# A change to a kernel

A Trainium2 kernel in raw Bass. Each change is traced through the code before it is run; then its result is given, and at the end why.

## The inputs

The reference program's inputs, by name, type and shape:

~~~text
x: float32 [128, 32, 512]
itok_B_0_23: int32 [128]
itok_B_0_7: int32 [128]
L0_cond_W: float32 [512, 512]
L0_cond_b: float32 [512]
L0_cond_lora_As: float32 [32, 512, 16]
L0_cond_lora_Bs: float32 [32, 16, 512]
L0_ffn_W_gate: float32 [1376, 512]
L0_ffn_W_up: float32 [1376, 512]
L0_ffn_W_down: float32 [512, 1376]
L1_cond_W: float32 [512, 512]
L1_cond_Wr: float32 [8, 512]
L1_cond_A: float32 [8, 16, 512]
L1_cond_B: float32 [8, 512, 16]
L1_ffn_W_base: float32 [512, 512]
L1_ffn_b_base: float32 [512]
L1_ffn_W_router: float32 [8, 512]
L1_ffn_A: float32 [8, 16, 512]
L1_ffn_B: float32 [8, 512, 16]
~~~

## The kernel

This version passes the check below. Parts that the changes do not touch are left out, as marked.

~~~python
import concourse.bass as bass
from concourse import mybir
F32 = mybir.dt.float32
F32R = mybir.dt.float32r
I32 = mybir.dt.int32
ALU = mybir.AluOpType
ACT = mybir.ActivationFunctionType
AXX = mybir.AxisListType.X
P = 128
TOK = 512
LANG_BIAS = 5.0
SCALING = 2.0
DMA = 16
def plain(ap):
    return ap.bitcast(F32)
def build(nc, x, slots, langs, w0, b0, ab_table, w_gate, w_up, w_down, wb1, rhs2, ra1, b2t, b1, out):
    NT, KC, _, _ = x.shape
    D = KC * P
    NF = w_gate.shape[0]
    NP = NF // 2
    NS = NT // 2
    n_batch = slots.shape[0] * slots.shape[1]
    SEQ = NT * TOK // n_batch
    R = 16
    GB = P // R
    GT = GB * SEQ
    NG = TOK // GT
    E = P // R
    LH = E + E * R
    TC = TOK // P
# ... lines 31 to 33 left out
    def region(nbytes):
        start = at[0]
        at[0] += (nbytes + 31) // 32 * 32
        return start
    def sb(name, shape, dt, offset):
        return nc.alloc_sbuf_tensor_at(name, [P] + list(shape), dt, offset=offset)
    W = 4
    ROW = TOK * W
    N_W = 12
    N_OP = 8
# ... lines 44 to 53 left out
    def within(start, nbytes):
        o[0], o[1] = start, start + nbytes
    def work(name, shape, dt):
        n = W
        for s in shape:
            n *= s
        h = sb(name, shape, dt, o[0])
        o[0] += (n + 31) // 32 * 32
        assert o[0] <= o[1], name
        return h
# ... lines 64 to 126 left out
    m2_hi = work("m2_hi", [KC + 1, D], F32R)
    m2_lo_at = o[0]
    m2_lo = work("m2_lo", [KC + 1, D], F32R)
    wb1_sb = sb("wb1", [KC + 1, D], F32, m2_lo_at)
    rhs2_sb = sb("rhs2", [KC, D + LH], F32, rhs2_lo_at)
    xt_hi = work("xt_hi", [KC, 2 * LH], F32R)
    xt_lo = work("xt_lo", [KC, 2 * LH], F32R)
    ra2 = work("ra2", [LH], F32)
# ... lines 135 to 168 left out
    before = work("before", [E, E], F32)
# ... lines 170 to 181 left out
    banks = [nc.alloc_psum_tensor(f"bank{i}", [P, TOK], F32) for i in range(8)]
    acc, ring = banks[:KC], banks[KC:]
    bank_a, bank_y, bank_w, bank_z = (banks[i::4] for i in range(4))
    c_dram = nc.dram_tensor("c_scratch", list(x.shape), F32, kind="Internal").ap()
    x2_dram = nc.dram_tensor("x2_scratch", list(x.shape), F32, kind="Internal").ap()
    wgu_dram = nc.dram_tensor("wgu_scratch", [NF, 8, P, 4 * P], F32, kind="Internal").ap()
    wd_dram = nc.dram_tensor("wd_scratch", [NP, 8, P, 4 * P], F32, kind="Internal").ap()
    ws_dram = nc.dram_tensor("ws_scratch", [2, P, 4 * P], F32, kind="Internal").ap()
    sem = nc.alloc_semaphore
# ... lines 191 to 218 left out
    pe_acc, pe_ring = sem("pe_acc"), sem("pe_ring")
    pe_slot = sem("pe_slot")
    ay_done, yz_done, p7s_done = sem("ay_done"), sem("yz_done"), sem("p7s_done")
    silu1_done, silu2_done = sem("silu1_done"), sem("silu2_done")
    gc21_done, gc22_done = sem("gc21_done"), sem("gc22_done")
    h1_done, h2_done = sem("h1_done"), sem("h2_done")
    day_done, dyz_done, dp7s_done, wx_done = (sem(f"{n}_done") for n in ("day", "dyz", "dp7s", "wx"))
    dp7x_done, dz22_done = sem("dp7x_done"), sem("dz22_done")
    out11_done, out12_done, out21_done, out22_done = (sem(f"out{n}_done") for n in (11, 12, 21, 22))
    x_hi, x_lo = sem("x_hi"), sem("x_lo")
    l_hi, l_lo = sem("l_hi"), sem("l_lo")
    w0_hi_done, w0_lo_done = sem("w0_hi_done"), sem("w0_lo_done")
    a_hi_done = sem("a_hi_done")
    b_hi_done, b_lo_done = sem("b_hi_done"), sem("b_lo_done")
    lh_hi_done, lh_lo_done = sem("lh_hi_done"), sem("lh_lo_done")
    c_closed, l_closed = sem("c_closed"), sem("l_closed")
    act_freed, dve_freed = sem("act_freed"), sem("dve_freed")
    fold_hi_done, fold_lo_done = sem("fold_hi_done"), sem("fold_lo_done")
    m2_eye_done, m2_hi_done, xt_hi_done = sem("m2_eye_done"), sem("m2_hi_done"), sem("xt_hi_done")
    rows_done = sem("rows_done")
    dve_chain = sem("dve_chain")
    diff_done, expo_done, picked_done = sem("diff_done"), sem("expo_done"), sem("picked_done")
    hg_done = [sem(f"hg_done{i}") for i in range(2)]
    hg1t_done, hgt_hi_done = sem("hg1t_done"), sem("hgt_hi_done")
    def nth(t, m=KC - 1):
        return t * KC + m + 1
    c_ring = [("a", 0, g, "dve") for g in range(NG)] + [("h", 0, 0, "dve")]
    c_ring += [("a", 1, g, "dve") for g in range(NG)]
    for t in range(NT):
        if 0 < t < NT - 1:
            c_ring += [("a", t + 1, g, "dve") for g in range(NG)]
        if t + 1 < NT:
            c_ring += [("h", t + 1, 0, "dve")]
    l_ring = []
    for i in range(KC + 1):
        l_ring += [("wide", i, 0, "dve"), ("slim", i, 0, "dve" if i < KC else "act")]
    l_ring += [("rx", 0, c, "act") for c in range(TC)] + [("rx", 1, c, "act") for c in range(TC)]
    l_ring += [("th", 0, 0, "dve"), ("rh", 0, 0, "dve"), ("rh", 0, 1, "dve"), ("th", 0, 1, "dve")]
    l_ring += [("th", 1, 0, "dve"), ("rh", 1, 0, "dve"), ("rh", 1, 1, "dve")]
    l_ring += [("rx", 2, c, "act") for c in range(TC)] + [("th", 1, 1, "dve")]
    for t in range(1, NT):
        if t + 1 < NT:
            l_ring += [("th", 0, t + 1, "dve"), ("rh", t + 1, 0, "dve"), ("rh", t + 1, 1, "dve")]
        if t + 2 < NT:
            l_ring += [("rx", t + 2, c, "act") for c in range(TC)]
        if t + 1 < NT:
            l_ring += [("th", 1, t + 1, "dve")]
    ring_order = c_ring + l_ring
    ring_at = {use[:3]: n for n, use in enumerate(ring_order)}
    freed_at = []
    n_freed = {"act": 0, "dve": 0}
    for use in ring_order:
        n_freed[use[3]] += 1
        freed_at.append((act_freed if use[3] == "act" else dve_freed, n_freed[use[3]]))
    ring_bank_at = [n % 4 for n in range(len(c_ring))] + [n % 4 for n in range(len(l_ring))]
    def ring_bank(*use):
        return ring[ring_bank_at[ring_at[use]]]
    def ring_full(*use):
        return ring_at[use] + 1
    def ring_freed(*use):
        return freed_at[ring_at[use]]
    hgt_turn = {use[1:3]: n + 1 for n, use in enumerate([u for u in l_ring if u[0] == "th"])}
# ... lines 281 to 287 left out
    IDENT, MASK, BEFORE, EXPERT = 3, 6, 8, 9
    W_ORDER = [1, 2, 4, 5, 6, 7, 3]
# ... lines 290 to 293 left out
    def d_due(t, m):
        n, q = len(d_steps) + 1, KC * t + m
        return range(n * q // d_points, n * (q + 1) // d_points) if q < d_points else range(0)
    def dt_stores(r):
        return len([n for n in range(len(d_steps)) if n % 4 == r])
    def pairs_of(g):
        return min(2, NP - 2 * g)
    ORDER = [1, 7, 6, 2, 5, 4, 3]
# ... lines 302 to 306 left out
    N_SLOT = len(slot_order)
    slot_at = {use: n for n, use in enumerate(slot_order)}
    N_G = 7 * NF
    LEAD = 10
    def w_moves(n):
        return n // N_W + 1
    def slot_n(s, *use):
        return N_SLOT * s + slot_at[use]
    D_ORDER = ORDER
    def op_n(s, i, p):
        return (len(D_ORDER) * s + D_ORDER.index(i)) * NP + p
    op_order = [(i, p) for i in D_ORDER for p in range(NP)]
    op_source = {1: h11, 6: h11, 2: h21, 7: h_t3, 5: h12, 4: h_t3, 3: h22}
    C_ORDER = [1, 2, 3, 7, 5, 6, 4]
    cop_source = {1: c11, 6: c11, 2: c21, 7: c_t3, 5: c12, 4: c21, 3: c22}
    def cop_n(s, q, i):
        return (2 * s + q) * 7 + C_ORDER.index(i) + 1
    cop_order = [(q, i) for q in range(2) for i in C_ORDER]
    def cop_due(t, m):
        part = {(NT - 2, 1): (0, 4), (NT - 2, 2): (4, 7), (NT - 1, 1): (7, 11), (NT - 1, 2): (11, 14)}.get((t, m), (0, 0))
        return cop_order[part[0]:part[1]]
    def l_slot(t):
        return t % 3
    def g_views(n):
        j, i = divmod(n, 7)
        i = ORDER[i]
        r = j % 2
        src = {1: wg_raw[r][:, 0:2, :], 2: wg_raw[r][:, 2:4, :], 4: wu_raw[r][:, 2:4, :],
               5: gs[r][0], 6: gs[r][1], 7: gs[r][2], 3: gs[r][3]}[i]
        hi, lo = (wring[n % N_W][:, half:half + 2 * P].rearrange("p (q c) -> p q c", q=2) for half in (0, 2 * P))
        return hi, lo, src[:, :, :]
    def d_views(n):
        if n == len(d_steps):
            src = wd_raw[n_groups % 2][:, 0, 0, :].rearrange("p (b c) -> p b c", b=2)
            return dt_[n % 4][:, :, 0, :], dt_[n % 4][:, :, 1, :], src
        g, i = d_steps[n]
        c, r = pairs_of(g), wd_raw[g % 2]
        src = {1: r[:, 0:c, 0, 0:2 * P], 2: r[:, 0:c, 1, 0:2 * P], 4: r[:, 0:c, 1, 2 * P:],
               5: ds[0][:, 0:c, :], 6: ds[1][:, 0:c, :], 7: ds[2][:, 0:c, :], 3: ds[3][:, 0:c, :]}[i]
        return dt_[n % 4][:, 0:c, 0, :], dt_[n % 4][:, 0:c, 1, :], src
    S_OF = {5: 1, 6: 2, 7: 3, 3: 4}
    fold_parts = [("wb1", i) for i in range(KC + 1)] + [("rhs2", k) for k in range(KC)]
    FOLD_BEHIND = dict(zip((20, 21, 25, 27, 28, 29, 30, 31, 33), fold_parts))
    def fold_views(which, i):
        if which == "wb1":
            return wb1_sb[:, i, :], m2_hi[:, i, :], m2_lo[:, i, :]
        return rhs2_sb[:, i, :], rhs2_hi[:, i, :], rhs2_lo[:, i, :]
    COP_BEHIND = dict(zip((11, 13, 14, 15, 16, 19, 20, 25, 27, 28, 29, 30, 31, 33), range(len(cop_order))))
    def sync_program(e):
        def load_x(t, ks=range(KC)):
            for k in ks:
                if k == 0 and t >= 2:
                    e.wait_ge(x_lo, nth(t - 2))
                e.dma_start(x_raw[t % 2][:, k, :], x[t, k]).then_inc(x_in[t % 2][k], DMA)
        def load_gate_up(j):
            if j >= 2:
                e.wait_ge(g_lo_done, 7 * (j - 1))
                e.wait_ge(gs_done, 4 * (j - 1))
            elif j == 0:
                e.wait_ge(x_lo, nth(NT - 2))
            e.dma_start(wg_raw[j % 2][:, :, :], w_gate[j]).then_inc(wg_in[j % 2], DMA)
            e.dma_start(wu_raw[j % 2][:, :, :], w_up[j]).then_inc(wu_in[j % 2], DMA)
        def store_gate_up(n):
            j, i = divmod(n, 7)
            e.wait_ge(g_lo_done, n + 1)
            e.dma_start(wgu_dram[j, ORDER[i]], plain(wring[n % N_W][:, :])).then_inc(w_moved[n % N_W], DMA)
        def load_c(s, q):
            if (s, q) != (0, 0):
                e.wait_ge(cop_lo_done, cop_n(s, q, C_ORDER[0]) - 1)
            for o_ in range(2):
                e.wait_ge(c_stored[o_], DMA * 2 * (2 * s + 2))
            e.dma_start(c11[:, :], c_dram[2 * s, q]).then_inc(cst_in[0], DMA)
            e.dma_start(c12[:, :], c_dram[2 * s + 1, q]).then_inc(cst_in[1], DMA)
            e.dma_start(c21[:, :], c_dram[2 * s, 2 + q]).then_inc(cst_in[2], DMA)
            e.dma_start(c22[:, :], c_dram[2 * s + 1, 2 + q]).then_inc(cst_in[3], DMA)
        def load_slot(n):
# ... lines 383 to 394 left out
            src = {"g": wgu_dram[a, b] if kind == "g" else None, "d": wd_dram[b, a] if kind == "d" else None,
                   "s": ws_dram[a] if kind == "s" else None}[kind]
            e.dma_start(plain(wring[n % N_W][:, :]), src).then_inc(w_moved[n % N_W], DMA)
        def load_down(g):
            if g >= 2:
                e.wait_ge(dt_lo_done, d_turn[g - 2, 3] + 1)
            if g < n_groups:
                n = pairs_of(g)
                src = w_down[4 * g * P:(4 * g + 2 * n) * P, :].rearrange("(r k p) d -> p r k d", r=n, k=2)
                e.dma_start(wd_raw[g % 2][:, 0:n, :, :], src).then_inc(wd_in[g % 2], DMA)
            else:
                e.dma_start(wd_raw[g % 2][:, 0, 0, :], w_down[2 * NP * P:NF * P, :]).then_inc(wd_in[g % 2], DMA)
        def store_down(n):
            e.wait_ge(dt_lo_done, n + 1)
            if n == len(d_steps):
                e.dma_start(ws_dram.rearrange("b p f -> p b f"),
                            plain(dt_[n % 4][:, :, :, :]).rearrange("p b h c -> p b (h c)")).then_inc(ws_stored, DMA)
                return
            g, i = d_steps[n]
            c = pairs_of(g)
            e.dma_start(wd_dram[2 * g:2 * g + c, i].rearrange("r p f -> p r f"),
                        plain(dt_[n % 4][:, 0:c, :, :]).rearrange("p r h c -> p r (h c)")).then_inc(dt_stored[n % 4], DMA)
        def extras(s, pos):
            if pos == slot_at["g", NF - 1, 1] and s + 1 < NS:
# ... lines 419 to 456 left out
        def load_unit(t):
            for n in ("c11", "c12", "c21", "c22"):
                for mp in range(2):
                    e.wait_ge(x2_stored[n, mp], DMA * (t // 2 + 1))
            if t in (1, 2):
                e.wait_ge(pe_slot, NS * N_SLOT)
            if t >= 3:
                e.wait_ge(l_closed, nth(t - 3))
                e.wait_ge(pe_acc, nth(NT + t - 3))
            for k in range(KC):
                e.dma_start(raw[l_slot(t)][:, k, :], x2_dram[t, k]).then_inc(raw_in[l_slot(t)][k], DMA)
# ... lines 468 to 509 left out
    def pool_program(e):
        def gather(t):
            for g in range(NG):
                col = NG * t + g
                if t > 0:
                    e.wait_ge(pe_ring, ring_full("a", t - 1, g))
                    e.wait_ge(b_lo_done, col - NG + 1)
                else:
                    e.wait_ge(rows_done, 1)
                e.indirect_dma_start(
                    out=ab[g][:, :], out_offset=None, in_=ab_table,
                    in_offset=bass.IndirectOffsetOnAxis(ap=row_i[:, col:col + 1], axis=0),
                ).then_inc(ab_in[g], DMA)
# ... lines 523 to 554 left out
        def t3_t1(s, p):
            n = NP * s + p
            e.wait_ge(h2_done, NF * s + 2 * p + 2)
            e.wait_ge(h1_done, NF * s + 2 * p + 2)
            if s > 0:
                e.wait_ge(op_lo_done, op_n(s - 1, 4, p) + 1)
            e.tensor_tensor(h_t3[p][:, :], h22[p][:, :], h12[p][:, :], ALU.subtract).then_inc(t3_done, 1)
            e.wait_ge(t3_done, n + 1)
            e.tensor_tensor(h12[p][:, :], h12[p][:, :], h11[p][:, :], ALU.subtract).then_inc(t1_done, 1)
        def t2(s, p):
            e.wait_ge(t1_done, NP * s + p + 1)
            e.wait_ge(op_lo_done, op_n(s, 1, p) + 1)
            e.tensor_tensor(h11[p][:, :], h22[p][:, :], h12[p][:, :], ALU.subtract).then_inc(t2_done, 1)
        def t4(s, p):
            e.wait_ge(t2_done, NP * s + p + 1)
            e.wait_ge(op_lo_done, op_n(s, 7, p) + 1)
            e.tensor_tensor(h_t3[p][:, :], h21[p][:, :], h11[p][:, :], ALU.subtract).then_inc(t4_done, 1)
# ... lines 572 to 618 left out
        e.wait_ge(ra1_in, DMA)
        e.tensor_copy(xt_hi[:, :, 0:LH], ra1_sb[:, :, :]).then_inc(pool_late_hi, 1)
        e.wait_ge(pool_late_hi, 1)
        e.tensor_tensor(xt_lo[:, :, 0:LH], ra1_sb[:, :, :], plain(xt_hi[:, :, 0:LH]),
# ... lines 623 to 625 left out
        e.wait_ge(pool_late_hi, 2)
        e.tensor_tensor(b2_lo[:, :], b2_raw[:, :], plain(b2_hi[:, :]), ALU.subtract).then_inc(pool_late, 1)
    def act_program(e):
        def split_x(t):
            for k in range(KC):
                e.wait_ge(x_in[t % 2][k], DMA * (t // 2 + 1))
                if k == 0 and t >= 2:
                    e.wait_ge(pe_acc, nth(t - 2))
                e.activation(xa_hi[t % 2][:, k, :], x_raw[t % 2][:, k, :], ACT.Copy).then_inc(x_hi, 1)
                if t == 0:
                    e.wait_ge(w0_in[k], DMA)
                    e.activation(w0_hi[:, k, :], w0_raw[:, k, :], ACT.Copy).then_inc(w0_hi_done, 1)
        def turn_a(t):
            for g in range(NG):
                e.wait_ge(pe_ring, ring_full("a", t, g))
                if t > 0:
                    e.wait_ge(pe_ring, ring_full("h", t - 1, 0))
                bank = ring_bank("a", t, g)
                e.activation(a_hi[:, g, :, :], bank[:, :].rearrange("p (k c) -> p k c", k=KC),
                             ACT.Copy).then_inc(a_hi_done, 1)
                e.wait_ge(ab_in[g], DMA * (t + 1))
                if t > 1:
                    e.wait_ge(pe_acc, nth(t - 2))
                e.activation(b_hi[t % 2][:, g, :], ab[g][:, D:2 * D], ACT.Copy).then_inc(b_hi_done, 1)
        def lora_in(t):
            e.wait_ge(dve_freed, ring_freed("h", t, 0)[1])
            if t > 1:
                e.wait_ge(pe_acc, nth(t - 2))
            e.activation(lh_hi[t % 2][:, :], h_masked[:, :], ACT.Copy).then_inc(lh_hi_done, 1)
        def close_c(t, m):
            e.wait_ge(pe_acc, nth(t, m))
            n = 2 * t + m // 2
            if n > 0:
                e.wait_ge(c_stored[m % 2], DMA * n)
            e.activation(c_out[m % 2][:, :], acc[m][:, :], ACT.Identity, bias=b0_sb[:, m:m + 1]).then_inc(c_closed, 1)
        def gate_up_hi(n):
            j, i = divmod(n, 7)
            i = ORDER[i]
            hi, _, src = g_views(n)
            if i in S_OF:
                e.wait_ge(gs_done, 4 * j + {7: 1, 5: 2, 6: 3, 3: 4}[i])
            else:
                e.wait_ge((wu_in if i == 4 else wg_in)[j % 2], DMA * (j // 2 + 1))
            if n >= N_W:
                e.wait_ge(pe_slot, n - N_W + 1)
                e.wait_ge(w_moved[n % N_W], DMA * w_moves(n - N_W))
            e.activation(hi, src, ACT.Copy).then_inc(g_hi_done, 1)
        def down_hi(n):
            hi, _, src = d_views(n)
# ... lines 675 to 682 left out
            if n >= 4:
                e.wait_ge(dt_stored[n % 4], DMA * (n // 4))
            e.activation(hi, src, ACT.Copy).then_inc(dt_hi_done, 1)
        def cop_split(s, q, i):
            n = 2 * s + q
# ... lines 688 to 695 left out
            else:
                e.wait_ge({4: c_t4_done, 5: c_t1_done, 6: c_t2_done, 7: c_t3_done}[i], n + 1)
            e.activation(cop_hi[i][:, q, :], cop_source[i][:, :], ACT.Copy).then_inc(cop_hi_done, 1)
        def op_split(s, i, p):
            n = op_n(s, i, p)
# ... lines 701 to 709 left out
            else:
                e.wait_ge({4: t4_done, 5: t1_done, 6: t2_done, 7: t3_done}[i], NP * s + p + 1)
            e.activation(op_hi[n % N_OP][:, :], op_source[i][p][:, :], ACT.Copy).then_inc(op_hi_done, 1)
        def begin_y(s, j):
            b, n = j % 2, NF * s + j
            e.wait_ge(pe_slot, slot_n(s, "g", j, 1) + 1)
            if j >= 2:
                e.wait_ge(gc21_done, n - 1)
            elif s > 0:
                e.wait_ge(out21_done, 2 * (s - 1) + b + 1)
            e.activation(bank_y[b][:, :], bank_a[b][:, :], ACT.Copy).then_inc(ay_done, 1)
        def copy_7(s, j):
            b, n = j % 2, NF * s + j
            e.wait_ge(pe_slot, slot_n(s, "g", j, 7) + 1)
            if n >= 2:
                e.wait_ge(h1_done, n - 1)
            e.activation(p7s[b][:, :], bank_w[b][:, :], ACT.Copy).then_inc(p7s_done, 1)
        def begin_z(s, j):
            b = j % 2
            e.wait_ge(pe_slot, slot_n(s, "g", j, 6) + 1)
            if j < 2 and s > 0:
                e.wait_ge(out12_done, 2 * (s - 1) + b + 1)
            e.activation(bank_z[b][:, :], bank_y[b][:, :], ACT.Copy).then_inc(yz_done, 1)
        def silu1(s, j):
            n = NF * s + j
            e.wait_ge(pe_slot, slot_n(s, "g", j, 2) + 1)
            if n >= 2:
                e.wait_ge(h1_done, n - 1)
            e.activation(s1[j % 2][:, :], bank_a[j % 2][:, :], ACT.Silu).then_inc(silu1_done, 1)
        def silu2(s, j):
            n = NF * s + j
            e.wait_ge(pe_slot, slot_n(s, "g", j, 3) + 1)
            if n >= 2:
                e.wait_ge(h2_done, n - 1)
            if s > 0 and j < 2:
                e.wait_ge(x2_stored["c12", j], DMA * s)
            e.activation(s2[j % 2][:, :], bank_z[j % 2][:, :], ACT.Silu).then_inc(silu2_done, 1)
        def h10_split(s, t):
            e.wait_ge(h1_done if t == 0 else h2_done, NF * (s + 1))
            if s > 0:
                e.wait_ge(pe_slot, slot_n(s - 1, "s", 0, 0) + 1)
            e.activation(h10_hi[t][:, :], (s1, s2)[t][0][:, :], ACT.Copy).then_inc(h10_hi_done, 1)
        def down_begin_y(s, mp):
            e.wait_ge(pe_slot, slot_n(s, "d", 1, NP - 1) + 1)
            e.wait_ge(gc21_done, NF * (s + 1))
            e.activation(bank_y[mp][:, :], bank_a[mp][:, :], ACT.Copy).then_inc(day_done, 1)
        def down_copy_7(s, mp):
            e.wait_ge(pe_slot, slot_n(s, "d", 7, NP - 1) + 1)
            e.wait_ge(h2_done, NF * (s + 1))
            e.activation(v[mp][:, :], bank_w[mp][:, :], ACT.Copy).then_inc(dp7s_done, 1)
        def down_begin_z(s, mp):
            e.wait_ge(pe_slot, slot_n(s, "d", 6, NP - 1) + 1)
            e.activation(bank_z[mp][:, :], bank_y[mp][:, :], ACT.Copy).then_inc(dyz_done, 1)
        def down_begin_w(s, mp):
            e.wait_ge(dp7x_done, 2 * s + mp + 1)
            e.wait_ge(x_second_in[mp], 2 * DMA * (s + 1))
            e.activation(bank_w[mp][:, :], s1[mp][:, :], ACT.Copy).then_inc(wx_done, 1)
        def fold_split(which, i):
            e.wait_ge(wb1_in if which == "wb1" else rhs2_in, DMA)
            first, hi, _ = fold_views(which, i)
            e.activation(hi, first, ACT.Copy).then_inc(fold_hi_done, 1)
        def weight_product(i):
            e.wait_ge(pe_ring, ring_full("slim", i, 0))
            if i < KC:
                e.wait_ge(m2_eye_done, i + 1)
            e.activation(m2_hi[:, i, :], ring_bank("wide", i, 0)[:, :], ACT.Copy).then_inc(m2_hi_done, 1)
            bank = ring_bank("slim", i, 0)
            if i < KC:
                e.activation(xt_hi[:, i, LH:2 * LH], bank[:, 0:LH], ACT.Copy).then_inc(xt_hi_done, 1)
            else:
                e.activation(ra2[:, :], bank[:, 0:LH], ACT.Copy).then_inc(act_freed, 1)
        def split_unit(t):
            s = l_slot(t)
            if t == 0:
                e.wait_ge(op_lo_done, NS * len(op_order))
            for k in range(KC):
                e.wait_ge(raw_in[s][k], DMA * (t // 3 + 1))
                if k == 0 and t >= 3:
                    e.wait_ge(pe_acc, nth(NT + t - 3))
                e.activation(act_hi[s][:, k, :], raw[s][:, k, :], ACT.Copy).then_inc(l_hi, 1)
        def route_x(t):
            for c in range(TC):
                e.wait_ge(pe_ring, ring_full("rx", t, c))
                if c == 0 and t >= 2:
                    e.wait_ge(hg_done[1], t - 1)
                e.activation(lx[t % 2][:, c, :], ring_bank("rx", t, c)[:, 0:2 * LH], ACT.Copy).then_inc(act_freed, 1)
        def router(i, t):
            e.wait_ge(diff_done, router_turn[i, t])
            if router_turn[i, t] > 1:
                e.wait_ge(picked_done, router_turn[i, t] - 1)
            e.activation(expo[:, :, :], diff[:, :, :], ACT.Exp).then_inc(expo_done, 1)
        def turn_h(i, t):
            e.wait_ge(pe_ring, ring_full("th", i, t))
            bank = ring_bank("th", i, t)
            if i == 0:
                if t > 0:
                    e.wait_ge(pe_ring, ring_full("rh", t - 1, 1))
                e.activation(hg1t[:, :], bank[:, :], ACT.Copy).then_inc(hg1t_done, 1)
                if t > 1:
                    e.wait_ge(pe_acc, nth(NT + t - 2))
            elif t > 0:
                e.wait_ge(pe_acc, nth(NT + t - 1))
            hi = hg1_hi[t % 2] if i == 0 else hg2_hi
            e.activation(hi[:, :], bank[:, :], ACT.Copy).then_inc(hgt_hi_done, 1)
        e.dma_start(slot_i[:, :], slots.unsqueeze(1).to_broadcast([GB, R, n_batch // GB])).then_inc(slots_in, DMA)
        split_x(0)
# ... lines 816 to 837 left out
        def make(s, j, k):
            if s == 0 and LEAD + 7 * j + k < N_G:
                gate_up_hi(LEAD + 7 * j + k)
# ... lines 841 to 878 left out
        def close_l(t, m):
            e.wait_ge(pe_acc, nth(NT + t, m))
            if t == 0:
                e.wait_ge(x2_stored["c11" if m < 2 else "c21", m % 2], DMA * NS)
            else:
                e.wait_ge(out_done[m], DMA * t)
            e.activation(res[m][:, :], acc[m][:, :], ACT.Identity, bias=b1_sb[:, m:m + 1]).then_inc(l_closed, 1)
# ... lines 886 to 920 left out
    def dve_program(e):
        links = [0]
        def linked(op):
            links[0] += 1
            return op.then_inc(dve_chain, 1)
# ... lines 926 to 938 left out
        def turn_a(t):
            for g in range(NG):
                e.wait_ge(a_hi_done, NG * t + g + 1)
                bank = ring_bank("a", t, g)
                e.tensor_tensor(a_lo[:, g, :, :], bank[:, :].rearrange("p (k c) -> p k c", k=KC),
                                plain(a_hi[:, g, :, :]), ALU.subtract).then_inc(dve_freed, 1)
                e.wait_ge(b_hi_done, NG * t + g + 1)
                e.tensor_tensor(b_lo[t % 2][:, g, :], ab[g][:, D:2 * D], plain(b_hi[t % 2][:, g, :]),
                                ALU.subtract).then_inc(b_lo_done, 1)
        def lora_in(t):
            e.wait_ge(pe_ring, ring_full("h", t, 0))
            if t == 0:
                e.wait_ge(pool_const, MASK)
# ... lines 952 to 954 left out
            e.scalar_tensor_tensor(
                out=h_masked[:, :].rearrange("p (g c) -> p g c", g=NG),
                in0=ring_bank("h", t, 0)[:, :].rearrange("p (g c) -> p g c", g=NG), scalar=SCALING,
                in1=own_batch[:, :].unsqueeze(1).to_broadcast([P, NG, GT]),
                op0=ALU.mult, op1=ALU.mult).then_inc(dve_freed, 1)
            e.wait_ge(lh_hi_done, t + 1)
            e.tensor_tensor(lh_lo[t % 2][:, :], h_masked[:, :], plain(lh_hi[t % 2][:, :]),
                            ALU.subtract).then_inc(lh_lo_done, 1)
        def gate_up_lo(n):
            e.wait_ge(g_hi_done, n + 1)
            hi, lo, src = g_views(n)
            e.tensor_tensor(lo, src, plain(hi), ALU.subtract).then_inc(g_lo_done, 1)
        def down_lo(n):
            e.wait_ge(dt_hi_done, n + 1)
            hi, lo, src = d_views(n)
            e.tensor_tensor(lo, src, plain(hi), ALU.subtract).then_inc(dt_lo_done, 1)
        def cop_rest(s, q, i):
            n = 2 * s + q
# ... lines 973 to 989 left out
        def op_rest(s, i, p):
            n = op_n(s, i, p)
            e.wait_ge(op_hi_done, n + 1)
            e.tensor_tensor(op_lo[n % N_OP][:, :], op_source[i][p][:, :], plain(op_hi[n % N_OP][:, :]),
                            ALU.subtract).then_inc(op_lo_done, 1)
        def h10_rest(s, t):
            e.wait_ge(h10_hi_done, 2 * s + t + 1)
            e.tensor_tensor(h10_lo[t][:, :], (s1, s2)[t][0][:, :], plain(h10_hi[t][:, :]),
                            ALU.subtract).then_inc(h10_lo_done, 1)
        def sum_c22(s, j):
            b = j % 2
            e.wait_ge(pe_slot, slot_n(s, "g", j, 5) + 1)
            e.wait_ge(p7s_done, NF * s + j + 1)
            if s > 0 and j < 2:
                e.wait_ge(x2_stored["c22", b], DMA * s)
            e.tensor_tensor(v[b][:, :], bank_z[b][:, :], p7s[b][:, :], ALU.add).then_inc(gc22_done, 1)
        def sum_c21(s, j):
            b = j % 2
            e.wait_ge(pe_slot, slot_n(s, "g", j, 4) + 1)
            e.tensor_tensor(p7s[b][:, :], bank_y[b][:, :], p7s[b][:, :], ALU.add).then_inc(gc21_done, 1)
        def product_1(s, j):
            b, n = j % 2, NF * s + j
            e.wait_ge(silu1_done, n + 1)
            e.wait_ge(gc21_done, n + 1)
            dst = s1[0] if j == NF - 1 else (h11, h21)[j % 2][j // 2]
            e.tensor_tensor(dst[:, :], s1[b][:, :], p7s[b][:, :], ALU.mult).then_inc(h1_done, 1)
        def product_2(s, j):
            b, n = j % 2, NF * s + j
            e.wait_ge(silu2_done, n + 1)
            e.wait_ge(gc22_done, n + 1)
            dst = s2[0] if j == NF - 1 else (h12, h22)[j % 2][j // 2]
            e.tensor_tensor(dst[:, :], s2[b][:, :], v[b][:, :], ALU.mult).then_inc(h2_done, 1)
        def down_7_residual(s, mp):
            e.wait_ge(pe_slot, slot_n(s, "d", 7, NP - 1) + 1)
            e.wait_ge(res_in[2 + mp], DMA * (s + 1))
            e.tensor_tensor(res[2 + mp][:, :], bank_w[mp][:, :], res[2 + mp][:, :], ALU.add).then_inc(dp7x_done, 1)
        def down_z22(s, mp):
            e.wait_ge(pe_slot, slot_n(s, "d", 5, NP - 1) + 1)
            e.wait_ge(dp7s_done, 2 * s + 2)
            e.tensor_tensor(v[mp][:, :], bank_z[mp][:, :], v[mp][:, :], ALU.add).then_inc(dz22_done, 1)
        def out21(s, mp):
            e.wait_ge(pe_slot, slot_n(s, "s", 1, 0) + 1)
            e.wait_ge(dp7x_done, 2 * s + mp + 1)
            e.tensor_tensor(res[2 + mp][:, :], bank_y[mp][:, :], res[2 + mp][:, :], ALU.add).then_inc(out21_done, 1)
        def out22(s, mp):
            e.wait_ge(pe_slot, slot_n(s, "s", 1, 0) + 1)
            e.wait_ge(dz22_done, 2 * s + mp + 1)
            e.tensor_tensor(v[mp][:, :], bank_w[mp][:, :], v[mp][:, :], ALU.add).then_inc(out22_done, 1)
        def out11(s, mp):
            e.wait_ge(pe_slot, slot_n(s, "s", 0, 0) + 1)
            e.wait_ge(res_in[mp], DMA * (s + 1))
            e.tensor_tensor(res[mp][:, :], bank_a[mp][:, :], res[mp][:, :], ALU.add).then_inc(out11_done, 1)
        def out12(s, mp):
            e.wait_ge(pe_slot, slot_n(s, "d", 3, NP - 1) + 1)
            e.wait_ge(x_second_in[mp], 2 * DMA * (s + 1))
            e.tensor_tensor(s2[mp][:, :], bank_z[mp][:, :], s2[mp][:, :], ALU.add).then_inc(out12_done, 1)
        def split_unit(t):
            s = l_slot(t)
            for k in range(KC):
                e.wait_ge(l_hi, nth(t, k))
                e.tensor_tensor(act_lo[s][:, k, :], raw[s][:, k, :], plain(act_hi[s][:, k, :]),
                                ALU.subtract).then_inc(l_lo, 1)
        def fold_rest(which, i):
            e.wait_ge(fold_hi_done, fold_parts.index((which, i)) + 1)
            first, hi, lo = fold_views(which, i)
            e.tensor_tensor(lo, first, plain(hi), ALU.subtract).then_inc(fold_lo_done, 1)
        def weight_product(i):
            if i < KC:
                e.wait_ge(pe_ring, ring_full("slim", i, 0))
                own = ring_bank("wide", i, 0)[:, i * P:(i + 1) * P]
                e.tensor_tensor(own, own, ident[:, :], ALU.add).then_inc(m2_eye_done, 1)
            e.wait_ge(m2_hi_done, i + 1)
            e.tensor_tensor(m2_lo[:, i, :], ring_bank("wide", i, 0)[:, :], plain(m2_hi[:, i, :]),
                            ALU.subtract).then_inc(dve_freed, 1)
            if i < KC:
                e.wait_ge(xt_hi_done, i + 1)
                e.tensor_tensor(xt_lo[:, i, LH:2 * LH], ring_bank("slim", i, 0)[:, 0:LH],
                                plain(xt_hi[:, i, LH:2 * LH]), ALU.subtract).then_inc(dve_freed, 1)
        def over(ap):
            return ap[:, :].unsqueeze(2).to_broadcast([P, TC, E])
        def router(i, t):
            mine = lx[t % 2][:, :, i * LH:(i + 1) * LH]
            if i == 0:
                e.wait_ge(act_freed, ring_freed("rx", t, TC - 1)[1])
            else:
                e.wait_ge(dve_freed, ring_freed("rh", t, 1)[1])
            e.wait_ge(dve_chain, links[0])
            if i == 0:
                linked(e.scalar_tensor_tensor(
                    out=logit[:, :, :], in0=lang_hot[:, TC * t:TC * t + TC, :], scalar=LANG_BIAS,
                    in1=mine[:, :, 0:E], op0=ALU.mult, op1=ALU.add))
                logits = logit[:, :, :]
                e.wait_ge(dve_chain, links[0])
            else:
                logits = mine[:, :, 0:E]
            linked(e.tensor_reduce(top[:, :], logits, AXX, ALU.max))
            e.wait_ge(dve_chain, links[0])
            if router_turn[i, t] > 1:
                e.wait_ge(expo_done, router_turn[i, t] - 1)
            e.tensor_tensor(diff[:, :, :], logits, over(top), ALU.subtract).then_inc(diff_done, 1)
            if i == 0:
                keys, weight = logits, expo[:, :, :]
            else:
                e.wait_ge(expo_done, router_turn[i, t])
                linked(e.tensor_reduce(z_sum[:, :], expo[:, :, :], AXX, ALU.add))
                e.wait_ge(dve_chain, links[0])
                linked(e.reciprocal(z_inv[:, :], z_sum[:, :]))
                e.wait_ge(dve_chain, links[0])
                linked(e.tensor_tensor(prob[:, :, :], expo[:, :, :], over(z_inv), ALU.mult))
                e.wait_ge(dve_chain, links[0])
                keys, weight = prob[:, :, :], prob[:, :, :]
            other = keys.unsqueeze(2).to_broadcast([P, TC, E, E])
            own = keys.unsqueeze(3).to_broadcast([P, TC, E, E])
            linked(e.tensor_tensor(greater[:, :, :, :], other, own, ALU.is_gt))
            linked(e.tensor_tensor(equal[:, :, :, :], other, own, ALU.is_equal))
            e.wait_ge(dve_chain, links[0])
            linked(e.tensor_tensor(equal[:, :, :, :], equal[:, :, :, :],
                                   before[:, :, :].unsqueeze(1).to_broadcast([P, TC, E, E]), ALU.mult))
            e.wait_ge(dve_chain, links[0])
            linked(e.tensor_tensor(greater[:, :, :, :], greater[:, :, :, :], equal[:, :, :, :], ALU.add))
            e.wait_ge(dve_chain, links[0])
            linked(e.tensor_reduce(rank[:, :, :], greater[:, :, :, :], AXX, ALU.add))
            e.wait_ge(dve_chain, links[0])
            e.wait_ge(expo_done, router_turn[i, t])
            e.scalar_tensor_tensor(out=picked[:, :, :], in0=rank[:, :, :], scalar=1.5, in1=weight,
                                   op0=ALU.is_lt, op1=ALU.mult).then_inc(picked_done, 1)
            e.wait_ge(picked_done, router_turn[i, t])
            linked(e.tensor_reduce(p_sum[:, :], picked[:, :, :], AXX, ALU.add))
            e.wait_ge(dve_chain, links[0])
            linked(e.reciprocal(p_inv[:, :], p_sum[:, :]))
            e.wait_ge(dve_chain, links[0])
            linked(e.scalar_tensor_tensor(out=gate[:, :, :], in0=picked[:, :, :], scalar=SCALING,
                                          in1=over(p_inv), op0=ALU.mult, op1=ALU.mult))
            e.wait_ge(dve_chain, links[0])
            if t > 0:
                e.wait_ge(pe_ring, ring_full("th", i, t - 1))
            e.tensor_tensor(
                hg[i][:, :, :, :], mine[:, :, E:LH].rearrange("p c (e r) -> p c e r", e=E),
                gate[:, :, :].unsqueeze(3).to_broadcast([P, TC, E, R]), ALU.mult).then_inc(hg_done[i], 1)
            e.wait_ge(hg_done[i], t + 1)
        def turn_h(i, t):
            e.wait_ge(hgt_hi_done, hgt_turn[i, t])
            hi, lo = (hg1_hi[t % 2], hg1_lo[t % 2]) if i == 0 else (hg2_hi, hg2_lo)
            e.tensor_tensor(lo[:, :], ring_bank("th", i, t)[:, :], plain(hi[:, :]),
                            ALU.subtract).then_inc(dve_freed, 1)
        def route_h(t):
            for half in range(2):
                e.wait_ge(pe_ring, ring_full("rh", t, half))
                part = lx[t % 2][:, 2 * half:2 * half + 2, LH:2 * LH]
                e.tensor_tensor(part, part, ring_bank("rh", t, half)[:, 0:2 * LH].rearrange("p (c n) -> p c n", c=2),
                                ALU.add).then_inc(dve_freed, 1)
        e.memset(plain(warm[:, :]), 0.0).then_inc(warm_done, 1)
        e.wait_ge(pool_const, 1)
        linked(e.tensor_single_scalar(r_i[:, :], part_i[:, :], R - 1, ALU.bitwise_and))
# ... lines 1144 to 1172 left out
        def make(s, j, ks):
            for k in ks:
                if s == 0 and LEAD + 7 * j + k < N_G:
                    gate_up_lo(LEAD + 7 * j + k)
# ... lines 1177 to 1241 left out
    def pe_program(e):
        def mm(out_ap, lhs, rhs, start, stop):
            return e.matmul(out_ap, lhs, rhs, start=start, stop=stop, skip_group_check=True)
        def mm3(out_ap, w_hi, w_lo, v_hi, v_lo, start, stop):
            mm(out_ap, w_hi, v_hi, start, False)
            mm(out_ap, w_hi, v_lo, False, False)
            return mm(out_ap, w_lo, v_hi, False, stop)
        def take_ring(*use):
            n = ring_at[use]
            first = len(c_ring)
            if n in range(first, first + 4):
                last_of_f = (out11_done, out21_done, out22_done, out12_done)[n - first]
                e.wait_ge(last_of_f, 2 * NS)
            elif n >= 4:
                e.wait_ge(*freed_at[n - 4])
            return ring_bank(*use)
        def turn_a(t):
            for g in range(NG):
                e.wait_ge(ab_in[g], DMA * (t + 1))
                if t == 0:
                    e.wait_ge(pool_const, IDENT)
                bank = take_ring("a", t, g)
                for k in range(KC):
                    done = e.transpose(bank[:, k * P:(k + 1) * P], ab[g][:, k * P:(k + 1) * P], ident[:, :])
                done.then_inc(pe_ring, 1)
        def lora_in(t):
            s = t % 2
            bank = take_ring("h", t, 0)
            for g in range(NG):
                e.wait_ge(*ring_freed("a", t, g))
                for k in range(KC):
                    if g == 0:
                        e.wait_ge(x_lo, nth(t, k))
                    tok = slice(g * GT, (g + 1) * GT)
                    done = mm3(bank[:, tok], a_hi[:, g, k, :], a_lo[:, g, k, :],
                               xa_hi[s][:, k, tok], xa_lo[s][:, k, tok], k == 0, k == KC - 1)
            done.then_inc(pe_ring, 1)
        def cond_base(t, m, k):
            mm3(acc[m][:, :], w0_hi[:, k, m * P:(m + 1) * P], w0_lo[:, k, m * P:(m + 1) * P],
                xa_hi[t % 2][:, k, :], xa_lo[t % 2][:, k, :], k == 0, False)
        def cond_lora(t, m):
            s = t % 2
            for g in range(NG):
                tok = slice(g * GT, (g + 1) * GT)
                done = mm3(acc[m][:, tok], b_hi[s][:, g, m * P:(m + 1) * P], b_lo[s][:, g, m * P:(m + 1) * P],
                           lh_hi[s][:, tok], lh_lo[s][:, tok], False, g == NG - 1)
            done.then_inc(pe_acc, 1)
        def take_slot(n):
            if n < N_G:
                e.wait_ge(g_lo_done, n + 1)
            else:
                e.wait_ge(w_moved[n % N_W], DMA * w_moves(n))
            return wring[n % N_W]
        BANK_OF = {1: bank_a, 2: bank_a, 7: bank_w, 6: bank_y, 4: bank_y, 5: bank_z, 3: bank_z}
        def gate_up(s, j, i):
# ... lines 1297 to 1300 left out
            if s == 0 and j == 1 and i == 1:
                e.wait_ge(*ring_freed("h", NT - 1, 0))
            if i == 1 and j >= 2:
                e.wait_ge(silu1_done, n - 1)
# ... lines 1305 to 1345 left out
            wt = take_slot(slot_n(s, "s", half, 0))
            e.wait_ge(h10_lo_done, 2 * s + 2)
            if half == 1:
                e.wait_ge(wx_done, 2 * s + 2)
            else:
                e.wait_ge(dz22_done, 2 * s + 2)
            for mp in range(2):
                w_hi, w_lo = wt[:, mp * P:(mp + 1) * P], wt[:, (2 + mp) * P:(3 + mp) * P]
                first, second = (bank_a, bank_z) if half == 0 else (bank_y, bank_w)
                mm3(first[mp][:, :], w_hi, w_lo, h10_hi[0][:, :], h10_lo[0][:, :], False, True)
                done = mm3(second[mp][:, :], w_hi, w_lo, h10_hi[1][:, :], h10_lo[1][:, :], False, True)
            done.then_inc(pe_slot, 1)
        def weight_product(i):
            if i == 0:
                e.wait_ge(fold_lo_done, len(fold_parts))
            wide, slim = take_ring("wide", i, 0), take_ring("slim", i, 0)
            for out_ap, cols in ((wide[:, :], slice(0, D)), (slim[:, 0:LH], slice(D, D + LH))):
                for k in range(KC):
                    part = slice(k * P, (k + 1) * P)
                    done = mm3(out_ap, m2_hi[:, i, part], m2_lo[:, i, part],
                               rhs2_hi[:, k, cols], rhs2_lo[:, k, cols], k == 0, k == KC - 1)
                done.then_inc(pe_ring, 1)
        def route_x(t):
            v = l_slot(t)
            e.wait_ge(l_lo, nth(t))
            if t == 0:
                e.wait_ge(pool_late, 1)
                e.wait_ge(*ring_freed("wide", KC, 0))
                e.wait_ge(*ring_freed("slim", KC - 1, 0))
            for c in range(TC):
                bank = take_ring("rx", t, c)
                tok = slice(c * P, (c + 1) * P)
                for k in range(KC):
                    done = mm3(bank[:, 0:2 * LH], act_hi[v][:, k, tok], act_lo[v][:, k, tok],
                               xt_hi[:, k, :], xt_lo[:, k, :], k == 0, k == KC - 1)
                done.then_inc(pe_ring, 1)
        def turn_h(i, t):
            bank = take_ring("th", i, t)
            e.wait_ge(hg_done[i], t + 1)
            flat = hg[i][:, :, :, :].rearrange("p c e r -> p c (e r)")
            for c in range(TC):
                done = e.transpose(bank[:, c * P:(c + 1) * P], flat[:, c, :], ident[:, :])
            done.then_inc(pe_ring, 1)
        def route_h(t):
            e.wait_ge(hg1t_done, t + 1)
            if t == 0:
                e.wait_ge(*ring_freed("slim", KC, 0))
            for half in range(2):
                bank = take_ring("rh", t, half)
                for c2 in range(2):
                    c = 2 * half + c2
                    done = mm(bank[:, c2 * LH:(c2 + 1) * LH], hg1t[:, c * P:(c + 1) * P], ra2[:, :], True, True)
                done.then_inc(pe_ring, 1)
        def out_base(t, m):
            v = l_slot(t)
            if t == 0:
                e.wait_ge((out11_done, out21_done, out22_done, out12_done)[m], 2 * NS)
            else:
                e.wait_ge(l_closed, nth(t - 1, m))
            if m == 0:
                e.wait_ge(l_lo, nth(t))
            cols = slice(m * P, (m + 1) * P)
            for k in range(KC):
                mm3(acc[m][:, :], m2_hi[:, k, cols], m2_lo[:, k, cols],
                    act_hi[v][:, k, :], act_lo[v][:, k, :], k == 0, False)
            if m == 0:
                e.wait_ge(*ring_freed("th", 0, t))
            mm3(acc[m][:, :], m2_hi[:, KC, cols], m2_lo[:, KC, cols],
                hg1_hi[t % 2][:, :], hg1_lo[t % 2][:, :], False, False)
        def out_close(t, m):
            if m == 0:
                e.wait_ge(*ring_freed("th", 1, t))
            cols = slice(m * P, (m + 1) * P)
            mm3(acc[m][:, :], b2_hi[:, cols], b2_lo[:, cols], hg2_hi[:, :], hg2_lo[:, :],
                False, True).then_inc(pe_acc, 1)
        e.wait_ge(warm_done, 1)
        for _ in range(9):
# ... lines 1423 to 1490 left out
        def _(e):
            sync_program(e)
        @block.gpsimd
        def _(e):
            pool_program(e)
        @block.scalar
        def _(e):
            act_program(e)
        @block.vector
        def _(e):
            dve_program(e)
        @block.tensor
        def _(e):
            pe_program(e)
def kernel(x, itok_B_0_23, itok_B_0_7, L0_cond_W, L0_cond_b, L0_cond_lora_As, L0_cond_lora_Bs,
# ... lines 1506 to 1510 left out
    def chunked(w):
        w = np.asarray(w)
        return w.reshape(-1, P, w.shape[1]).transpose(1, 0, 2)
    def padded(w):
        w = np.asarray(w)
        return np.concatenate([w, np.zeros((-w.shape[0] % P, w.shape[1]), w.dtype)])
    def by_chunk(w):
        return w.reshape(-1, P, w.shape[1] // P, P).transpose(0, 3, 2, 1)
    def by_part(w):
        return w.reshape(w.shape[0] // P, P, -1, P).transpose(1, 2, 0, 3).reshape(P, w.shape[1] // P, -1)
    x = np.asarray(x)
    B, S, D = x.shape
# ... lines 1523 to 1545 left out
    args = {k: nc.dram_tensor(f"in_{k}", v.shape, mybir.dt.from_np(v.dtype), kind="ExternalInput").ap()
            for k, v in arrays.items()}
    out = nc.dram_tensor("out", (n_tiles, D // P, P, TOK), F32, kind="ExternalOutput").ap()
# ... lines 1549 to 1553 left out
~~~

## The check

Each version is built for the chip and then run in the instruction-level simulator with its race detector on. The run must end, and the outputs must be finite and agree with the reference within bounds. A version can fail by a data race, a semaphore race, a deadlock, NaN or inf, wrong values, a read of memory that it has not written, or a refusal by the build. The simulator fills memory that was never written with NaN and refuses most reads of bytes that still belong to an earlier tile.

## Change 1, to the kernel above

~~~diff
--- before.py
+++ after.py
@@ -234,7 +234,7 @@
     c_closed, l_closed = sem("c_closed"), sem("l_closed")
     act_freed, dve_freed = sem("act_freed"), sem("dve_freed")
     fold_hi_done, fold_lo_done = sem("fold_hi_done"), sem("fold_lo_done")
-    m2_eye_done, m2_hi_done, xt_hi_done = sem("m2_eye_done"), sem("m2_hi_done"), sem("xt_hi_done")
+    m2_eye_done, m2_hi_done, xt_hi_done, xt_lo_done = (sem(f"{n}_done") for n in ("m2_eye", "m2_hi", "xt_hi", "xt_lo"))
     rows_done = sem("rows_done")
     dve_chain = sem("dve_chain")
     diff_done, expo_done, picked_done = sem("diff_done"), sem("expo_done"), sem("picked_done")
@@ -251,7 +251,7 @@
             c_ring += [("h", t + 1, 0, "dve")]
     l_ring = []
     for i in range(KC + 1):
-        l_ring += [("wide", i, 0, "dve"), ("slim", i, 0, "dve" if i < KC else "act")]
+        l_ring += [("right", i, 0, "dve"), ("left", i, 0, "dve")]
     l_ring += [("rx", 0, c, "act") for c in range(TC)] + [("rx", 1, c, "act") for c in range(TC)]
     l_ring += [("th", 0, 0, "dve"), ("rh", 0, 0, "dve"), ("rh", 0, 1, "dve"), ("th", 0, 1, "dve")]
     l_ring += [("th", 1, 0, "dve"), ("rh", 1, 0, "dve"), ("rh", 1, 1, "dve")]
@@ -345,6 +345,11 @@
                5: ds[0][:, 0:c, :], 6: ds[1][:, 0:c, :], 7: ds[2][:, 0:c, :], 3: ds[3][:, 0:c, :]}[i]
         return dt_[n % 4][:, 0:c, 0, :], dt_[n % 4][:, 0:c, 1, :], src
     S_OF = {5: 1, 6: 2, 7: 3, 3: 4}
+    CUT = 3 * P
+    def eye_at(i):
+        if i == KC:
+            return None, None
+        return ("left", i * P) if (i + 1) * P <= CUT else ("right", i * P - CUT)
     fold_parts = [("wb1", i) for i in range(KC + 1)] + [("rhs2", k) for k in range(KC)]
     FOLD_BEHIND = dict(zip((20, 21, 25, 27, 28, 29, 30, 31, 33), fold_parts))
     def fold_views(which, i):
@@ -769,15 +774,17 @@
             first, hi, _ = fold_views(which, i)
             e.activation(hi, first, ACT.Copy).then_inc(fold_hi_done, 1)
         def weight_product(i):
-            e.wait_ge(pe_ring, ring_full("slim", i, 0))
-            if i < KC:
+            left, right = ring_bank("left", i, 0), ring_bank("right", i, 0)
+            own = xt_hi[:, i, LH:2 * LH] if i < KC else ra2[:, :]
+            e.wait_ge(pe_ring, ring_full("right", i, 0))
+            e.activation(own, right[:, D - CUT:D - CUT + LH], ACT.Copy).then_inc(xt_hi_done, 1)
+            e.wait_ge(pe_ring, ring_full("left", i, 0))
+            if eye_at(i)[0] == "right":
                 e.wait_ge(m2_eye_done, i + 1)
-            e.activation(m2_hi[:, i, :], ring_bank("wide", i, 0)[:, :], ACT.Copy).then_inc(m2_hi_done, 1)
-            bank = ring_bank("slim", i, 0)
-            if i < KC:
-                e.activation(xt_hi[:, i, LH:2 * LH], bank[:, 0:LH], ACT.Copy).then_inc(xt_hi_done, 1)
-            else:
-                e.activation(ra2[:, :], bank[:, 0:LH], ACT.Copy).then_inc(act_freed, 1)
+            e.activation(m2_hi[:, i, CUT:D], right[:, 0:D - CUT], ACT.Copy).then_inc(m2_hi_done, 1)
+            if eye_at(i)[0] == "left":
+                e.wait_ge(m2_eye_done, i + 1)
+            e.activation(m2_hi[:, i, 0:CUT], left[:, 0:CUT], ACT.Copy).then_inc(m2_hi_done, 1)
         def split_unit(t):
             s = l_slot(t)
             if t == 0:
@@ -1055,16 +1062,22 @@
             e.tensor_tensor(lo, first, plain(hi), ALU.subtract).then_inc(fold_lo_done, 1)
         def weight_product(i):
             if i < KC:
-                e.wait_ge(pe_ring, ring_full("slim", i, 0))
-                own = ring_bank("wide", i, 0)[:, i * P:(i + 1) * P]
+                side, at_col = eye_at(i)
+                e.wait_ge(pe_ring, ring_full(side, i, 0))
+                if side == "right":
+                    e.wait_ge(xt_hi_done, i + 1)
+                own = ring_bank(side, i, 0)[:, at_col:at_col + P]
                 e.tensor_tensor(own, own, ident[:, :], ALU.add).then_inc(m2_eye_done, 1)
-            e.wait_ge(m2_hi_done, i + 1)
-            e.tensor_tensor(m2_lo[:, i, :], ring_bank("wide", i, 0)[:, :], plain(m2_hi[:, i, :]),
+            left, right = ring_bank("left", i, 0), ring_bank("right", i, 0)
+            e.wait_ge(m2_hi_done, 2 * i + 1)
+            if i < KC:
+                e.tensor_tensor(xt_lo[:, i, LH:2 * LH], right[:, D - CUT:D - CUT + LH],
+                                plain(xt_hi[:, i, LH:2 * LH]), ALU.subtract).then_inc(xt_lo_done, 1)
+            e.tensor_tensor(m2_lo[:, i, CUT:D], right[:, 0:D - CUT], plain(m2_hi[:, i, CUT:D]),
                             ALU.subtract).then_inc(dve_freed, 1)
-            if i < KC:
-                e.wait_ge(xt_hi_done, i + 1)
-                e.tensor_tensor(xt_lo[:, i, LH:2 * LH], ring_bank("slim", i, 0)[:, 0:LH],
-                                plain(xt_hi[:, i, LH:2 * LH]), ALU.subtract).then_inc(dve_freed, 1)
+            e.wait_ge(m2_hi_done, 2 * i + 2)
+            e.tensor_tensor(m2_lo[:, i, 0:CUT], left[:, 0:CUT], plain(m2_hi[:, i, 0:CUT]),
+                            ALU.subtract).then_inc(dve_freed, 1)
         def over(ap):
             return ap[:, :].unsqueeze(2).to_broadcast([P, TC, E])
         def router(i, t):
@@ -1358,8 +1371,8 @@
         def weight_product(i):
             if i == 0:
                 e.wait_ge(fold_lo_done, len(fold_parts))
-            wide, slim = take_ring("wide", i, 0), take_ring("slim", i, 0)
-            for out_ap, cols in ((wide[:, :], slice(0, D)), (slim[:, 0:LH], slice(D, D + LH))):
+            right, left = take_ring("right", i, 0), take_ring("left", i, 0)
+            for out_ap, cols in ((right[:, 0:D - CUT + LH], slice(CUT, D + LH)), (left[:, 0:CUT], slice(0, CUT))):
                 for k in range(KC):
                     part = slice(k * P, (k + 1) * P)
                     done = mm3(out_ap, m2_hi[:, i, part], m2_lo[:, i, part],
@@ -1370,8 +1383,7 @@
             e.wait_ge(l_lo, nth(t))
             if t == 0:
                 e.wait_ge(pool_late, 1)
-                e.wait_ge(*ring_freed("wide", KC, 0))
-                e.wait_ge(*ring_freed("slim", KC - 1, 0))
+                e.wait_ge(xt_lo_done, KC)
             for c in range(TC):
                 bank = take_ring("rx", t, c)
                 tok = slice(c * P, (c + 1) * P)
@@ -1389,7 +1401,7 @@
         def route_h(t):
             e.wait_ge(hg1t_done, t + 1)
             if t == 0:
-                e.wait_ge(*ring_freed("slim", KC, 0))
+                e.wait_ge(*ring_freed("left", KC, 0))
             for half in range(2):
                 bank = take_ring("rh", t, half)
                 for c2 in range(2):
@@ -1404,6 +1416,8 @@
                 e.wait_ge(l_closed, nth(t - 1, m))
             if m == 0:
                 e.wait_ge(l_lo, nth(t))
+            if t == 0 and m == 0:
+                e.wait_ge(*ring_freed("left", KC, 0))
             cols = slice(m * P, (m + 1) * P)
             for k in range(KC):
                 mm3(acc[m][:, :], m2_hi[:, k, cols], m2_lo[:, k, cols],
~~~

### Trace

1. Hunks in the diff's order.
- Semaphores: `xt_lo_done` is added. The generator keeps the names `m2_eye_done`, `m2_hi_done` and `xt_hi_done`.
- `l_ring`: the pair wide/slim becomes right/left, and every entry is freed on "dve". The last slim was freed on "act" before.
- `CUT` and `eye_at` are new helpers.
- ACT `weight_product`: `xt_hi` or `ra2` comes first from the right bank, then `m2_hi` in two parts.
- DVE `weight_product`: eye add, `xt_lo`, and two `m2_lo` parts.
- PE `weight_product`: new output widths and a new order.
- PE `route_x`: two ring waits become `xt_lo_done`. `route_h` waits on left KC. `out_base` gets a new wait.

2. Shapes. `ring = banks[KC:]` is used modulo 4 with eight banks, so KC = 4 and D = 512. R = 16 gives E = 8 and LH = 136. CUT = 384. The right output is `right[:, 0:D - CUT + LH]`, 264 columns, from rhs2 columns 384 to 647. The left output is 384 columns, from 0 to 383. Both stay under the 512 fp32 of one bank. In right, columns 0 to 127 are product columns 384 to 511, and 128 to 263 are the LH part. The reader takes `right[:, D - CUT:D - CUT + LH]` = 128:264, and `m2_hi[:, i, CUT:D]` takes 0:128. All match.

3. Can the start flag of one product damage the other? Right and left have separate banks. In each, k = 0 starts and k = 3 stops over one column range. The Trainium skill's PSUM page says `first_mm` clears the bits of its own bank only. No damage.

4. Ring order. l_ring indices: right0 0, left0 1, right1 2, left1 3, right2 4, up to left4 9. Banks are the index modulo 4. PE takes right then left and increments `pe_ring` after right, then after left, so `ring_full` agrees with the counts. Indices 0 to 3 wait on the `out..._done` semaphores at 2 * NS. Index 4 waits for the freeing of right0, and index 8 for that of right2. DVE increments `dve_freed` after the right `m2_lo`, then after the left one: two per i, in list order, ten in all. `xt_lo` no longer increments it. ACT makes no `act_freed` increment here, and the table counts none; the first rx is then count 1, matching the first `route_x` copy.

5. The product is in place: PE reads `m2_hi[:, i, part]` while ACT will overwrite that row. Does the split let ACT write too early? ACT waits `ring_full("right", i, 0)` before only `xt_hi`/`ra2`, which PE does not read in this phase. It then waits `ring_full("left", i, 0)` before either `m2_hi` write. Left is issued last, and matmuls complete in program order, so all reads of row i are over. DVE writes `m2_lo` after `m2_hi_done` 2i+1, hence after the same wait.

6. Trip i = 0. `eye_at(0)` = ("left", 0). DVE waits left full and adds ident into left[0:128], while ACT may read right: different banks. ACT sets `m2_hi_done` to 1 from right, then waits `m2_eye_done` 1 before reading left. DVE waits 1, reads right for `xt_lo` and `m2_lo`, and waits 2 before reading left. ACT's right reads precede its count 1, and its left read precedes count 2, so no bank has two engines at once. DVE's reread of its own eye write passes through ACT's wait, so the same-engine read-after-write is covered.

7. Trip i = 2: left column 256, ending at 384 = CUT, inside left. The waits are 5 and 6, by the same pattern.

8. Trip i = 3: (3+1)*128 = 512 > 384, so ("right", 0). DVE waits right full and `xt_hi_done` 4. ACT has made exactly four such increments after its i = 3 copy, so its read of right is over before DVE writes there. PE may be writing left, another bank. ACT waits `m2_eye_done` 4 before reading right[0:128]. DVE then waits 7 and 8. Is there a cycle? ACT's `xt_hi` copy needs only PE, the eye add needs only that copy, and `m2_hi` needs the eye add. None.

9. Trip i = 4: `eye_at` gives None, so no eye wait; the DVE block is under `if i < KC`. ACT writes `ra2`, then counts 9 and 10. DVE waits 9 and 10 and frees right4 and left4.

10. For i < 3 DVE reads `xt_hi` after `m2_hi_done` 2i+1, not after `xt_hi_done`. Is the write complete? The `xt_hi` copy is the earlier ACT instruction. The Trainium skill's ScalarE queue statement is strict FIFO, and engine-attached updates fire on completion. It does not spell out completion order between two ACT instructions as it does for matmuls. Printed code uses a related chain on PE: `split_x` waits only `pe_acc` before overwriting `xa_hi`, which `lora_in` read under `pe_ring`. For ACT a strict in-order pipeline makes the later count cover the earlier one; a small doubt stays here. The same link covers `ra2` and the freeing of right for i < 3 and i = 4.

11. Reuse by rx. rx(0,0) is index 10, bank 2, and waits index 6, right3. rx(0,1) waits left3, rx(0,2) right4, rx(0,3) left4. Each DVE increment follows ACT's reads of that bank, and DVE's `xt_lo` read precedes the right increment in its in-order queue.

12. `route_x(0)` reads `xt_hi` and `xt_lo` for all k. The `LH:2 * LH` parts need four `xt_lo` writes: `xt_lo_done` KC = 4 is reached at i = 3, and each depends on its `xt_hi`. The `0:LH` parts come under `pool_late`. The old wait on wide KC also protected `m2_hi` and `m2_lo`. `route_x` does not read those; `out_base` does, and gets `ring_freed("left", KC, 0)` at t = 0, m = 0, the last of the ten `dve_freed` increments. Row 4 is included. Later m follow on the same queue.

13. `route_h(0)` reads `ra2` after left KC freed, which follows count 10 and so the `ra2` copy. It also waits `hg1t_done`.

14. Operand rules. Each DVE subtraction has one PSUM input and one SBUF input; the eye add reads one PSUM and `ident`. ACT writes SBUF. Slices are fp32-aligned and outputs are 4-byte. No SBUF is allocated. One semaphore is added; the total depends partly on omitted lines.

15. Omitted lines: the main sequences of ACT, DVE and PE are left out, so where `weight_product` and `out_base` are called cannot be read. Since the waits left in `route_x` are weaker than before and the `out_base` wait needs only the DVE `weight_product` work, no new circular need shows.

16. Weighing. Counts, banks and columns agree on every trip, and the in-place overwrite stays behind left full. The riskiest new access is DVE's eye add into right at i = 3 beside ACT's LH copy; `e.wait_ge(xt_hi_done, i + 1)` closes it. The early `route_x` is closed by `e.wait_ge(xt_lo_done, KC)` and the new `out_base` wait. What doubt remains is ACT completion order across two semaphores. The forecast is a pass.

Verdict before the run: it passes the check (chance of passing: 88 in 100).

### Result

The version passed the check. It also gave the right result on a Trainium2 chip.

## Why change 1 passed

A near version failed with a data race:

~~~text
PsumBankConflict: PSUM bank conflict (core 0): Activation READ(bank5) and the earlier DVE READ(bank5) both use PSUM bank 5, partitions 0-31, and nothing orders them: the earlier instruction is DVE instruction #665 and engine Activation is only synchronized with DVE instructions through #664.
Prior Instruction I-6043 : DVE TensorTensor wait:S[xt_hi_done]>=1 out=[dt.float32r@xt_lo_192_set+136:[[1088, 128], [1, 136]]] in=[dt.float32@bank5_set+128:[[512, 128], [1, 136]], dt.float32@xt_hi_191_set+136:[[1088, 128], [1, 136]]] op=AluOpType.subtract  update:S[xt_lo_done]++1
[cut]
~~~

From that version to this one (the hunks that bear on the fault; 4 others are left out):

~~~diff
--- before.py
+++ after.py
@@ -347,4 +347,8 @@
     S_OF = {5: 1, 6: 2, 7: 3, 3: 4}
     CUT = 3 * P
+    def eye_at(i):
+        if i == KC:
+            return None, None
+        return ("left", i * P) if (i + 1) * P <= CUT else ("right", i * P - CUT)
     fold_parts = [("wb1", i) for i in range(KC + 1)] + [("rhs2", k) for k in range(KC)]
     FOLD_BEHIND = dict(zip((20, 21, 25, 27, 28, 29, 30, 31, 33), fold_parts))
@@ -771,12 +775,15 @@
             e.activation(hi, first, ACT.Copy).then_inc(fold_hi_done, 1)
         def weight_product(i):
-            e.wait_ge(pe_ring, ring_full("slim", i, 0))
-            left, right = ring_bank("wide", i, 0), ring_bank("slim", i, 0)
+            left, right = ring_bank("left", i, 0), ring_bank("right", i, 0)
             own = xt_hi[:, i, LH:2 * LH] if i < KC else ra2[:, :]
+            e.wait_ge(pe_ring, ring_full("right", i, 0))
             e.activation(own, right[:, D - CUT:D - CUT + LH], ACT.Copy).then_inc(xt_hi_done, 1)
-            if i < KC:
+            e.wait_ge(pe_ring, ring_full("left", i, 0))
+            if eye_at(i)[0] == "right":
+                e.wait_ge(m2_eye_done, i + 1)
+            e.activation(m2_hi[:, i, CUT:D], right[:, 0:D - CUT], ACT.Copy).then_inc(m2_hi_done, 1)
+            if eye_at(i)[0] == "left":
                 e.wait_ge(m2_eye_done, i + 1)
             e.activation(m2_hi[:, i, 0:CUT], left[:, 0:CUT], ACT.Copy).then_inc(m2_hi_done, 1)
-            e.activation(m2_hi[:, i, CUT:D], right[:, 0:D - CUT], ACT.Copy).then_inc(m2_hi_done, 1)
         def split_unit(t):
             s = l_slot(t)
@@ -1056,18 +1063,19 @@
         def weight_product(i):
             if i < KC:
-                side, at_col = ("wide", i * P) if (i + 1) * P <= CUT else ("slim", i * P - CUT)
+                side, at_col = eye_at(i)
                 e.wait_ge(pe_ring, ring_full(side, i, 0))
+                if side == "right":
+                    e.wait_ge(xt_hi_done, i + 1)
                 own = ring_bank(side, i, 0)[:, at_col:at_col + P]
                 e.tensor_tensor(own, own, ident[:, :], ALU.add).then_inc(m2_eye_done, 1)
-            left, right = ring_bank("wide", i, 0), ring_bank("slim", i, 0)
-            e.wait_ge(xt_hi_done, i + 1)
+            left, right = ring_bank("left", i, 0), ring_bank("right", i, 0)
+            e.wait_ge(m2_hi_done, 2 * i + 1)
             if i < KC:
                 e.tensor_tensor(xt_lo[:, i, LH:2 * LH], right[:, D - CUT:D - CUT + LH],
                                 plain(xt_hi[:, i, LH:2 * LH]), ALU.subtract).then_inc(xt_lo_done, 1)
-            e.wait_ge(m2_hi_done, 2 * i + 1)
-            e.tensor_tensor(m2_lo[:, i, 0:CUT], left[:, 0:CUT], plain(m2_hi[:, i, 0:CUT]),
+            e.tensor_tensor(m2_lo[:, i, CUT:D], right[:, 0:D - CUT], plain(m2_hi[:, i, CUT:D]),
                             ALU.subtract).then_inc(dve_freed, 1)
             e.wait_ge(m2_hi_done, 2 * i + 2)
-            e.tensor_tensor(m2_lo[:, i, CUT:D], right[:, 0:D - CUT], plain(m2_hi[:, i, CUT:D]),
+            e.tensor_tensor(m2_lo[:, i, 0:CUT], left[:, 0:CUT], plain(m2_hi[:, i, 0:CUT]),
                             ALU.subtract).then_inc(dve_freed, 1)
         def over(ap):
~~~

The most fragile place is a bank that both ACT and DVE read. In `weight_product`, ACT reads the right bank twice (the LH part, then `m2_hi[:, i, CUT:D]`), and DVE reads it for `xt_lo` and `m2_lo`. Reads alone conflict. The message reports two READs of bank 5, and the Trainium skill's PSUM page measures a ScalarE read against a VectorE read as a collision.

The near version let DVE read for `xt_lo` after `e.wait_ge(xt_hi_done, i + 1)`. ACT still had its `m2_hi[:, i, CUT:D]` copy from that bank to make, ordered only behind `m2_eye_done`. The message shows this pair: the DVE read waits `S[xt_hi_done]>=1`, and ACT is synchronized only through DVE #664, likely the eye add. Bank 5 is `ring[1]`, the slim bank at i = 0. The ACT copy is not printed in the message, so its identity is likely.

This version makes ACT copy `right[:, 0:D - CUT]` before the left part, and DVE waits `e.wait_ge(m2_hi_done, 2 * i + 1)`, which follows ACT's last read of right. At i = 3 the eye add goes into right, so it first waits `e.wait_ge(xt_hi_done, i + 1)`; ACT's next read of right waits `m2_eye_done`. For i < 3 the eye add reads and writes left before ACT's read of it, which waits `m2_eye_done`; DVE reads left for `m2_lo` only after `2 * i + 2`.

The trace in hindsight. The forecast was right. Step 6 decided it, with "ACT's right reads precede its count 1, and its left read precedes count 2"; step 8 added the i = 3 eye add. 

Recounted: right holds 128 + 136 = 264 columns, the left bank 384; `m2_hi_done` goes to 1 and 2 at i = 0, 7 and 8 at i = 3, 9 and 10 at i = 4; rx(0,0) at index 10 waits for index 6, right3.

Step 10 left open whether a later ACT count covers the earlier `xt_hi` copy. The simulator's race detector accepts it; the chip run gave the right result once, which does not prove the order on every run. Step 15 rested on left-out call sites, and the result settles that no deadlock arises there.

To carry over. When a PSUM bank is split into parts that two engines read, check that the second engine waits for the first engine's last read of that bank, not its first, even when both only read, unless the first engine's next read of that bank itself waits for the second engine's access.
